# A change to a kernel

A Trainium2 kernel in raw Bass. Each change is traced through the code before it is run; then its result is given, and at the end why.

## The inputs

From the reference program:

~~~python
kernel_name = 'mk_gnn_resnorm_d4_gnn_r64_961fe4'
~~~

The reference program's inputs, by name, type and shape:

~~~text
x: float32 [50000, 256]
src: int32 [25000]
dst: int32 [25000]
edge_attr_64: float32 [25000, 64]
edge_weight: float32 [25000]
L0_gnn_W: float32 [512, 256]
L0_gnn_b: float32 [256]
L1_gnn_W: float32 [256, 256]
L1_gnn_A: float32 [1, 576]
L2_gnn_ln6_g: float32 [256]
L2_gnn_ln6_b: float32 [256]
L2_gnn_W6: float32 [256, 256]
L2_gnn_b6: float32 [256]
L2_gnn_ln7_g: float32 [256]
L2_gnn_ln7_b: float32 [256]
L2_gnn_W7: float32 [256, 256]
L2_gnn_b7: float32 [256]
L2_gnn_Wp: float32 [256, 256]
L2_gnn_bp: float32 [256]
L3_gnn_W1: float32 [256, 256]
L3_gnn_att_src1: float32 [4, 64]
L3_gnn_att_dst1: float32 [4, 64]
L3_gnn_b1: float32 [256]
L3_gnn_W2: float32 [256, 256]
L3_gnn_att_src2: float32 [4, 64]
L3_gnn_att_dst2: float32 [4, 64]
L3_gnn_b2: float32 [256]
~~~

## The kernel

This version passes the check below. Parts that the changes do not touch are left out, as marked.

~~~python
from contextlib import ExitStack
import concourse.bass as bass
from concourse import mybir
F32 = mybir.dt.float32
BF16 = mybir.dt.bfloat16
I32 = mybir.dt.int32
ALU = mybir.AluOpType
ACT = mybir.ActivationFunctionType
AX = mybir.AxisListType
P = 128
D = 256
N = 50000
E = 25000
EDIM = 64
HEADS = 4
HID = D // HEADS
GT = 2
# ... lines 18 to 21 left out
NQ = NPAD // P
# ... lines 23 to 34 left out
BANK = 512
CHUNK = 9
NCHUNK = ETILES // CHUNK
def build(nc, a, out):
    ctx = ExitStack()
    with ctx:
        def sb(name, shape, dt=F32):
            return ctx.enter_context(nc.sbuf_tensor(name, shape, dt))
# ... lines 43 to 94 left out
class Phase:
# ... lines 96 to 108 left out
    def sb(self, name, shape, dt=F32):
        return self.ctx.enter_context(self.nc.sbuf_tensor(name + self.tag, shape, dt))
    def ps(self, name, shape, dt=F32):
        return self.ctx.enter_context(self.nc.psum_tensor(name + self.tag, shape, dt))
    def sem(self, name):
        s = self.nc.alloc_semaphore(name + self.tag)
        self.sems.append(s)
        return s
# ... lines 117 to 143 left out
        loads = [0]
# ... lines 145 to 258 left out
            g["t_" + name] = ctx.enter_context(nc.sbuf_tensor("tmp_" + name, shape, F32))
# ... lines 260 to 266 left out
        R = [EROWS, 2 * P]
        names = ("src", "dst", "prev", "next")
        ints = {k: ph.sb("i_" + k, R, I32) for k in names}
        rows = {k: ph.sb("r_" + k, R) for k in names}
# ... lines 271 to 280 left out
        before, total = ph.sb("beforehand", [EROWS, 4]), ph.sb("total", [P, 4])
# ... lines 282 to 470 left out
                        last_ = dve.tensor_scalar(diag[:, k, h, :], g["ident"][0:EROWS, 0:EROWS], wsides[:, k, h:h + 1], None, ALU.mult)
# ... lines 472 to 515 left out
                    last_ = dve.tensor_copy(g["wside"][:, :, k].rearrange("p (q h) -> p h q", h=2),
                                            pc[2][:, k, :].rearrange("p (h q) -> p h q", h=2)[:, :, 0:EROWS])
                dve.tensor_scalar(masks[:, 0:1], g["pidx"][:], 0.0, None, ALU.is_equal)
                link(dve.tensor_scalar(masks[:, 1:2], g["pidx"][:], float(P - 1), None, ALU.is_equal))
                link(dve.tensor_scalar(lane[:], g["wside"][:, :, 1], masks[:, 1:2], None, ALU.mult))
                link(dve.scalar_tensor_tensor(g["wlane"][:], g["wside"][:, :, 0], masks[:, 0:1], lane[:], ALU.mult, ALU.add))
# ... lines 522 to 537 left out
        hot = [ph.sb(f"hot{k}", [P, CHUNK, P]) for k in range(2)]
# ... lines 539 to 638 left out
                    dve.tensor_tensor(hot[c % 2][:], iotas, wide(g["slot"][:, c * CHUNK:(c + 1) * CHUNK], CHUNK),
                                      ALU.is_equal).then_inc(hotted, 1)
# ... lines 641 to 651 left out
                dve.tensor_tensor(g["dis2"][:], g["dis"][:], g["dis"][:], ALU.mult).then_inc(asked, 1)
# ... lines 653 to 699 left out
        self.eng, self.sem, self.base, self.n = eng, sem, 0, 0
    def mark(self, ins):
        self.n += 1
        ins.then_inc(self.sem, 1)
        return self.base + self.n
    def wait(self, mark):
        self.eng.wait_ge(self.sem, mark)
# ... lines 707 to 720 left out
    def tile(self, j, first=0):
        return bass.ds(self.count(GT, first + j), 1)
    def slot(self, ring):
        assert HALF % ring == 0
        return self.off % ring
# ... lines 726 to 728 left out
    def before(self):
        return Turn(self.i, self.off * 2 - 2)
def need(eng, sem, turn, back=0):
    n = turn.count(1, 1 - back)
    if isinstance(n, int) and n <= 0:
        return
    if not isinstance(n, int):
        assert PEEL * HALF + turn.off + 1 - back >= 1
    eng.wait_ge(sem, n)
def landed(eng, sems, turn, size):
    ring = len(sems)
    eng.wait_ge(sems[turn.slot(ring)], turn.turns(ring, size))
# ... lines 741 to 750 left out
def in_turn(eng, stages, steps=None, links=(0, 0), rounds=0):
    last = max(lag for lag, _, _ in stages)
    assert last < PEEL * SL
    def step(i, r):
        running = []
        for lag, kind, f in stages:
            if (r - lag) % 2 == kind and (not isinstance(i, int) or 0 <= i * SL + r - lag < NG):
                running.append(f(Turn(i, r - lag)))
        running = [f for f in running if f is not None]
        while running:
            running = [f for f in running if next(f, StopIteration) is not StopIteration]
    for k in range(PEEL):
        for r in range(SL):
            step(k, r)
    each = HALF * (links[0] + links[1]) + rounds
    with eng.Fori(PEEL, NIT) as i:
        if steps:
            start = steps.n
            steps.base, steps.n = start + (i - PEEL) * each, 0
        for r in range(SL):
            step(i, r)
        if steps:
            assert steps.n == each, (steps.n, each)
    if steps:
        steps.base, steps.n = start + (NIT - PEEL) * each, 0
    for r in range(last):
        step(NIT + r // SL, r % SL)
# ... lines 778 to 782 left out
def turn_over(pe, bank, x, ident):
    for c in range(2):
        for j in range(GT):
            last = pe.transpose(bank[:, c, j, :], x[:, j, c * P:(c + 1) * P], ident[:])
    return last
def times(pe, bank, xT, w, lo, hi, first=True):
# ... lines 789 to 798 left out
def moments(dve, steps, passed, y, st, mv):
    for j in range(GT):
        last = dve.bn_stats(st[:, j, :], y[:, j, :])
    mark = steps.mark(last)
# ... lines 803 to 806 left out
        last = dve.bn_aggr(mv[:, j, :], st[:, j, :])
    return last
def coefficients(dve, steps, std, mv, coef):
    mark = steps.mark(dve.reciprocal(coef[:, 0, :], std))
# ... lines 811 to 815 left out
        last = act.activation(out[:, j, 0:D], y[:, j, 0:D], ACT.Identity, scale=coef[:, 0, j:j + 1], bias=coef[:, 1, j:j + 1])
    return last
def carried(dve, steps, w, aT, prev, turn):
    for j in range(GT):
        p = prev[:, :, GT - 1, :] if j == 0 else aT[:, :, 0, :]
        for side in range(2):
            c = side * (P - 1)
            last = dve.scalar_tensor_tensor(aT[:, :, j, c:c + 1], p[:, :, c:c + 1], w[:, turn.tile(j), side], aT[:, :, j, c:c + 1],
                                            ALU.mult, ALU.add)
        if j == 0:
            mark = steps.mark(last)
            yield
            steps.wait(mark)
    return last
def sage_phase(nc, a, g):
    RG, R = 9, 3
    x = a["x"]
    with Phase(nc) as ph:
        row = [P, GT, D]
# ... lines 835 to 837 left out
        rows, xlo, xhi = ([ph.sb(f"{k}{s}", row) for s in range(RG)] for k in ("rows", "xlo", "xhi"))
        hot = [ph.sb(f"hot{s}", [P, GT, P]) for s in range(R)]
        aT, xT, hT = ([ph.sb(f"{k}{s}", [P, 2, GT, P]) for s in range(R)] for k in ("aT", "xT", "hT"))
# ... lines 841 to 849 left out
        pa = ph.ps("pa", [P, 2, GT, P])
        px = [ph.ps(f"px{e}", [P, 2, GT, P]) for e in range(2)]
        po = [ph.ps(f"po{e}", row) for e in range(2)]
# ... lines 853 to 856 left out
        hotted, summed, turned_a, carry_done = (ph.sem(n) for n in ("hotted", "summed", "turned_a", "carry_done"))
        turned, copied, product, rectified, squared, normed, added, spread, rooted, weighed, made, marked = (
# ... lines 859 to 861 left out
        with nc.Block() as block:
# ... lines 863 to 898 left out
            def _(pe):
                ident = g["ident"]
                def sums(t):
# ... lines 902 to 915 left out
                def products(e):
# ... lines 917 to 933 left out
            def _(act):
                def copies_a(t):
# ... lines 936 to 946 left out
                def relus(e):
# ... lines 948 to 959 left out
                def stds(e):
# ... lines 961 to 965 left out
                def outs(e):
# ... lines 967 to 976 left out
            def _(dve):
# ... lines 978 to 998 left out
                def carries(t):
# ... lines 1000 to 1003 left out
                def ys(e):
                    def f(t):
# ... lines 1006 to 1010 left out
                        mark = steps.mark(dve.tensor_scalar(least[e][s][:], norm[e][s][:], 1e-12, None, ALU.max))
                        yield
                        steps.wait(mark)
                        mark = steps.mark(dve.reciprocal(inv[e][s][:], least[e][s][:]))
# ... lines 1015 to 1025 left out
                def coefs(e):
# ... lines 1027 to 1051 left out
def edge_scores(nc, g, heads, src, beside):
# ... lines 1053 to 1057 left out
    with Phase(nc) as ph:
# ... lines 1059 to 1064 left out
        hot = [ph.sb(f"hot{k}", [P, CHUNK * P]) for k in range(2)]
        cols = ph.sb("cols", [P, nin, ETILES])
        rows = ph.sb("rows", [EROWS, nin, 2 * P])
# ... lines 1068 to 1084 left out
        with nc.Block() as block:
# ... lines 1086 to 1114 left out
            def _(pe):
                ident = g["ident"]
# ... lines 1117 to 1289 left out
class HiConvolutions:
    def __init__(self, ph, nc, g, banks):
        RG, R = 9, 3
        self.g, self.RG, self.R = g, RG, R
        row = [P, GT, D]
# ... lines 1295 to 1297 left out
        self.xT, self.zT = ([ph.sb(f"{k}{s}", [P, 2, GT, P]) for s in range(R)] for k in ("hT", "zT"))
        self.lane = Lane(ph, "hi", R)
        self.px, self.pz = (b.rearrange("p a (b i) -> p a b i", b=GT) for b in banks[0:2])
        self.po, self.po7 = banks[2:4]
# ... lines 1302 to 1308 left out
    def sync(self, sp):
        def loads(t):
# ... lines 1311 to 1320 left out
    def tensor(self, pe):
        g, R = self.g, self.R
# ... lines 1323 to 1326 left out
        def products(t):
            need(pe, self.copied, t)
            need(pe, self.biased, t, back=1)
            times(pe, self.po, self.xT[t.slot(R)], g["w6T"], 0, D).then_inc(self.product, 1)
        def transposes_z(t):
            need(pe, self.made, t)
            need(pe, self.copied_z, t, back=1)
            turn_over(pe, self.pz, self.z[t.slot(R)], g["ident"]).then_inc(self.turned_z, 1)
# ... lines 1335 to 1339 left out
    def scalar(self, act):
        g, R, lane = self.g, self.R, self.lane
        def copies(t):
            need(act, self.turned, t)
            need(act, self.product, t, back=R)
            act.activation(self.xT[t.slot(R)][:], self.px, ACT.Copy).then_inc(self.copied, 1)
        def relus(t):
            s = t.slot(R)
            need(act, self.biased, t)
            act.activation(self.t[s][:], self.t[s][:], ACT.Relu).then_inc(self.rectified, 1)
        def stds(t):
# ... lines 1351 to 1353 left out
        def outs(t):
# ... lines 1355 to 1359 left out
        def copies_z(t):
            need(act, self.turned_z, t)
            need(act, self.product7, t, back=R)
            act.activation(self.zT[t.slot(R)][:], self.pz, ACT.Copy).then_inc(self.copied_z, 1)
        def relus7(t):
            s = t.slot(R)
            need(act, self.biased7, t)
            act.activation(self.t7[s][:], self.t7[s][:], ACT.Relu).then_inc(self.rectified7, 1)
        in_turn(act, [(13, 1, relus7), (10, 1, copies_z), (8, 1, outs), (6, 1, stds), (4, 1, relus), (1, 1, copies)])
    def vector(self, dve):
        g, R, RG, lane = self.g, self.R, self.RG, self.lane
        steps = Steps(dve, self.step)
        def biases(t):
# ... lines 1373 to 1378 left out
        def ys(t):
# ... lines 1380 to 1387 left out
            last.then_inc(self.added, 1)
# ... lines 1389 to 1392 left out
        def coefs(t):
# ... lines 1394 to 1407 left out
        in_turn(dve, [(14, 1, ys7), (12, 1, biases7), (7, 1, coefs), (5, 1, ys), (3, 1, biases)], steps, links=(0, 2))
class HiFirstGat:
    def __init__(self, ph, nc, g, banks):
        R = 3
        self.g, self.R = g, R
        row = [P, GT, D]
# ... lines 1414 to 1417 left out
        self.po = banks[1:1 + GT]
# ... lines 1419 to 1421 left out
        self.p1s, self.p2s, self.scs = (tiled(g[k], NQ) for k in ("p1", "p2", "scores2"))
    def sync(self, sp):
        def loads(t):
# ... lines 1425 to 1432 left out
    def tensor(self, pe):
        g, R = self.g, self.R
        def transposes(t):
            need(pe, self.lifted, t)
            need(pe, self.copied, t, back=1)
            turn_over(pe, self.pv, self.ex[t.slot(R)], g["ident"]).then_inc(self.turned, 1)
        def products(t):
# ... lines 1440 to 1447 left out
    def scalar(self, act):
        g, R = self.g, self.R
        def elus(t):
# ... lines 1451 to 1454 left out
            act.activation(self.above[s][:], self.p[s][:], ACT.Relu).then_inc(self.exped, 1)
# ... lines 1456 to 1461 left out
        g, R = self.g, self.R
# ... lines 1463 to 1477 left out
class Batches:
# ... lines 1479 to 1491 left out
    def weights(self, dve, steps, turn):
        s = self.three(turn)
        if s:
            need(dve, self.rooted, turn)
            mark = steps.mark(dve.reciprocal(self.rstd[:, s, :], self.std[:, s, :]))
            yield
            steps.wait(mark)
# ... lines 1499 to 1504 left out
class HiLastGat:
    def __init__(self, ph, nc, g, banks):
        R, RG = 3, 9
        self.g, self.R, self.RG = g, R, RG
        row = [P, GT, D]
        self.passed, self.step = ph.sem("passed_hi"), ph.sem("vector_step_hi")
        self.p, self.ex, self.above, self.x3 = ([ph.sb(f"{k}{s}", row) for s in range(R)] for k in ("phi", "exhi", "abovehi", "x3hi"))
# ... lines 1512 to 1515 left out
        self.exped, self.lifted, self.added, self.made = (ph.sem(n + "_hi") for n in ("exped", "lifted", "added", "made"))
        self.ps, self.x3s = tiled(g["p2"], NQ), tiled(g["x3"], NQ)
# ... lines 1518 to 1524 left out
    def sync(self, sp):
        def loads(t):
# ... lines 1527 to 1533 left out
    def scalar(self, act):
        def elus(t):
# ... lines 1536 to 1539 left out
            act.activation(self.above[s][:], self.p[s][:], ACT.Relu).then_inc(self.exped, 1)
        def stds(t):
            self.stat.roots(act, t, self.g["eps"][:])
        def outs(t):
# ... lines 1544 to 1547 left out
    def vector(self, dve):
        R, stat = self.R, self.stat
        steps = Steps(dve, self.step)
        def ys(t):
# ... lines 1552 to 1558 left out
            dve.scalar_tensor_tensor(self.y[r][:], self.ex[s][:], -1.0, self.x3[s][:], ALU.add, ALU.add).then_inc(self.added, 1)
# ... lines 1560 to 1565 left out
        in_turn(dve, [(7, 1, weights), (3, 1, ys)], steps, links=(0, 1), rounds=3)
# ... lines 1567 to 1583 left out
def attention_phase(nc, g):
    RG, R = 9, 3
    with Phase(nc) as ph:
        row = [P, GT, D]
        passed, step, zeroed = ph.sem("passed"), ph.sem("vector_step"), ph.sem("zeroed")
        rows, xlo = ([ph.sb(f"{k}{s}", row) for s in range(RG)] for k in ("rows", "xlo"))
        ylo, zlo = ([ph.sb(f"{k}{s}", row) for s in range(R)] for k in ("ylo", "zlo"))
        hot = [ph.sb(f"hot{s}", [P, GT, P]) for s in range(R)]
        aT = [ph.sb(f"aT{s}", [P, 2, GT, P]) for s in range(R)]
        lo = Lane(ph, "lo", R)
        pa, po = ph.ps("pa", [P, 2, GT, P]), ph.ps("po", row)
        got, in_lo = (ph.ring(n, RG) for n in ("got", "in_lo"))
        out_lo = ph.ring("out_lo", R)
        hotted, summed, turned_a, carry_done, product, added_lo, made_lo = (
            ph.sem(n) for n in ("hotted", "summed", "turned_a", "carry_done", "product", "added_lo", "made_lo"))
        x1s, xzs = (tiled(g[k], NQ) for k in ("x1", "xz"))
        with nc.Block() as block:
            @block.gpsimd
            def _(pool):
                for m in range(PAIRS):
                    if m >= RG:
                        pool.wait_ge(summed, m - RG + 1)
# ... lines 1606 to 1617 left out
            def _(pe):
                def sums(t):
# ... lines 1620 to 1626 left out
                    last.then_inc(summed, 1)
                def product_lo(t):
                    need(pe, carry_done, t)
                    need(pe, added_lo, t, back=1)
                    times(pe, po, aT[t.slot(R)], g["w1T"], 0, D).then_inc(product, 1)
                in_turn(pe, [(4, 0, product_lo), (1, 0, sums)])
            @block.scalar
            def _(act):
                def copies_a(t):
# ... lines 1636 to 1638 left out
                    act.activation(aT[t.slot(R)][:], pa[:], ACT.Copy).then_inc(turned_a, 1)
# ... lines 1640 to 1650 left out
            def _(dve):
# ... lines 1652 to 1663 left out
                def carries(t):
# ... lines 1665 to 1667 left out
                    last.then_inc(carry_done, 1)
                def ys_lo(t):
# ... lines 1670 to 1673 left out
                    dve.tensor_tensor(ylo[s][:], po[:], xlo[t.slot(RG)][:], ALU.add).then_inc(added_lo, 1)
# ... lines 1675 to 1702 left out
def first_gcn_phase(nc, g):
    RG, R = 9, 3
    with Phase(nc) as ph:
        row = [P, GT, D]
        passed, step, zeroed = ph.sem("passed"), ph.sem("vector_step"), ph.sem("zeroed")
        rows, zin, yin, x1in = ([ph.sb(f"{k}{s}", row) for s in range(RG)] for k in ("rows", "zin", "yin", "x1in"))
        add, t_, r_, y6, z7 = ([ph.sb(f"{k}{s}", row) for s in range(R)] for k in ("add", "t", "r", "y6", "z7"))
        zh, x3, p1 = ([ph.sb(f"{k}{s}", row) for s in range(R)] for k in ("zh", "x3", "p1"))
        sc = [ph.sb(f"sc{s}", [P, GT, SCORES]) for s in range(R)]
        hot, own = ([ph.sb(f"{k}{s}", [P, GT, P]) for s in range(R)] for k in ("hot", "own"))
        aT, yT, xT = ([ph.sb(f"{k}{s}", [P, 2, GT, P]) for s in range(R)] for k in ("aT", "yT", "xT"))
        lo, hi = Lane(ph, "lo", R), Lane(ph, "hi", R)
        pa, py, px = (ph.ps(n, [P, 2, GT, P]) for n in ("pa", "py", "px"))
        po, po2 = ph.ps("po", row), ph.ps("po2", row)
        po3 = ph.ps("po3", [P, GT, BANK])
        got, in_z, in_y, in_x1 = (ph.ring(n, RG) for n in ("got", "in_z", "in_y", "in_x1"))
        out_y6, out_z7, out_x3, out_p1, out_sc = (ph.ring(n, R) for n in ("out_y6", "out_z7", "out_x3", "out_p1", "out_sc"))
        (hotted, summed, turned_a, carry_done, product_a, biased, rectified, added, made) = (
            ph.sem(n + "_lo") for n in ("hotted", "summed", "turned_a", "carry_done", "product", "biased", "rectified", "added", "made"))
        residual = ph.sem("residual")
        turned2, copied2, product2, joined, made_h, turned3, copied3, product3, rowed = (
            ph.sem(n + "_hi") for n in ("turned2", "copied2", "product2", "joined", "made", "turned3", "copied3", "product3", "rowed"))
        xzs, z7s, p1s = (tiled(g[k], NQ) for k in ("xz", "z7", "p1"))
        y6s, x3s, scs = tiled(g["y6"], NQ), tiled(g["x3"], NQ), tiled(g["scores"], NQ)
        with nc.Block() as block:
            @block.gpsimd
            def _(pool):
                for m in range(PAIRS):
                    if m >= RG:
                        pool.wait_ge(summed, m - RG + 1)
                    gathers(pool, rows[m % RG], g["xz"], g["srcpos"], m, got[m % RG])
            @block.sync
            def _(sp):
# ... lines 1736 to 1748 left out
                def store_x3(t):
                    need(sp, made_h, t)
                    store(sp, x3s, x3, out_x3, t, ETILES)
                def store_p1(t):
# ... lines 1753 to 1758 left out
            def _(pe):
                ident = g["ident"]
                def sums(t):
# ... lines 1762 to 1766 left out
                    for c in range(2):
                        for j in range(GT):
                            o, cs = pa[:, c, j, :], slice(c * P, (c + 1) * P)
                            pe.matmul(o, rows[r][:, j, cs], hot[s][:, j, :], start=True, stop=False)
                            last = pe.matmul(o, zin[r][:, j, cs], own[s][:, j, :], start=False, stop=True)
                    last.then_inc(summed, 1)
                def products_a(t):
                    need(pe, carry_done, t)
                    need(pe, biased, t, back=1)
                    times(pe, po, aT[t.slot(R)], g["w6T"], 0, D).then_inc(product_a, 1)
                def transposes2(t):
                    landed(pe, in_y, t, 16)
                    need(pe, copied2, t, back=1)
                    turn_over(pe, py, yin[t.slot(RG)], ident).then_inc(turned2, 1)
                def products2(t):
                    need(pe, copied2, t)
                    need(pe, joined, t, back=1)
                    times(pe, po2, yT[t.slot(R)], g["wpT"], 0, D).then_inc(product2, 1)
                def transposes3(t):
                    need(pe, made_h, t)
                    need(pe, copied3, t, back=1)
                    turn_over(pe, px, x3[t.slot(R)], ident).then_inc(turned3, 1)
                def products3(t):
                    need(pe, copied3, t)
                    need(pe, rowed, t, back=1)
                    times(pe, po3, xT[t.slot(R)], g["g1w"], 0, CW).then_inc(product3, 1)
                in_turn(pe, [(11, 1, products3), (9, 1, transposes3), (4, 1, products2), (4, 0, products_a), (2, 1, transposes2), (1, 0, sums)])
            @block.scalar
            def _(act):
                def copies_a(t):
# ... lines 1797 to 1799 left out
                    act.activation(aT[t.slot(R)][:], pa[:], ACT.Copy).then_inc(turned_a, 1)
                def copy(bank, buf, before, after, done):
                    def f(t):
                        need(act, before, t)
                        need(act, after, t, back=R)
                        act.activation(buf[t.slot(R)][:], bank[:], ACT.Copy).then_inc(done, 1)
                    return f
                def relu(src, dst, before, after, done):
                    def f(t):
# ... lines 1809 to 1811 left out
                        act.activation(dst[s][:], src[s][:], ACT.Relu).then_inc(done, 1)
# ... lines 1813 to 1824 left out
                def out_hi(t):
# ... lines 1826 to 1829 left out
                    scaled(act, x3[s], zh[s], hi.coef[s]).then_inc(made_h, 1)
                in_turn(act, [(10, 0, out_lo), (10, 1, copy(px, xT, turned3, product3, copied3)), (8, 1, out_hi), (8, 0, std(lo)),
                              (6, 1, std(hi)), (6, 0, relu(t_, r_, biased, added, rectified)),
                              (3, 1, copy(py, yT, turned2, product2, copied2)), (2, 0, copies_a)])
            @block.vector
            def _(dve):
                for s in range(R):
                    dve.memset(aT[s][:], 0.0)
                dve.memset(t_[0][:], 0.0).then_inc(zeroed, 1)
                dve.wait_ge(zeroed, 1)
                steps = Steps(dve, step)
                def hots(t):
                    s = t.slot(R)
                    need(dve, summed, t, back=R)
                    for j in range(GT):
                        dve.tensor_scalar(own[s][:, j, :], g["ident"][:], g["dis2"][:, t.tile(j)], None, ALU.mult)
                        last = dve.tensor_scalar(hot[s][:, j, :], g["iota"][:], g["slot"][:, t.tile(j)], g["normk"][:, t.tile(j)],
                                                 ALU.is_equal, ALU.mult)
                    last.then_inc(hotted, 1)
                def addends(t):
# ... lines 1850 to 1852 left out
                    steps.mark(last)
                def carries(t):
                    need(dve, turned_a, t)
                    need(dve, carry_done, t, back=1)
                    last = yield from carried(dve, steps, g["wside"], aT[t.slot(R)], aT[t.before().slot(R)], t)
                    last.then_inc(carry_done, 1)
                def biases(t):
                    s = t.slot(R)
                    need(dve, product_a, t)
                    need(dve, rectified, t, back=R)
                    dve.tensor_tensor(t_[s][:], po[:], add[s][:], ALU.add).then_inc(biased, 1)
                def ys(t):
                    s = t.slot(R)
                    need(dve, rectified, t)
                    freed(dve, out_y6, t, 16)
                    need(dve, made, t, back=R)
                    for j in range(GT):
                        last = dve.scalar_tensor_tensor(y6[s][:, j, :], zin[t.slot(RG)][:, j, :], g["inv2"][:, t.tile(j)], r_[s][:, j, :],
                                                        ALU.mult, ALU.add)
                    last.then_inc(added, 1)
                    yield
                    need(dve, added, t)
                    last = yield from moments(dve, steps, passed, y6[s], lo.st[s], lo.mv[s])
                    last.then_inc(lo.spread, 1)
                def coefs(lane):
                    def f(t):
                        s = t.slot(R)
                        need(dve, lane.rooted, t)
                        last = yield from coefficients(dve, steps, lane.std[s][:], lane.mv[s], lane.coef[s])
                        last.then_inc(lane.weighed, 1)
                    return f
                def residuals(t):
                    s = t.slot(R)
                    landed(dve, in_x1, t, 16)
                    need(dve, made_h, t, back=R)
                    for j in range(GT):
                        last = dve.scalar_tensor_tensor(zh[s][:, j, :], x1in[t.slot(RG)][:, j, :], g["k2"][:, t.tile(j)], g["bpw"][:],
                                                        ALU.mult, ALU.add)
                    last.then_inc(residual, 1)
                def joins(t):
                    s = t.slot(R)
                    need(dve, product2, t)
                    need(dve, residual, t)
                    dve.tensor_tensor(zh[s][:], po2[:], zh[s][:], ALU.add).then_inc(joined, 1)
                    yield
                    need(dve, joined, t)
                    last = yield from moments(dve, steps, passed, zh[s], hi.st[s], hi.mv[s])
                    last.then_inc(hi.spread, 1)
                def p1s_(t):
                    s = t.slot(R)
                    need(dve, product3, t)
                    freed(dve, out_p1, t, 16)
                    freed(dve, out_sc, t, 16)
                    dve.tensor_copy(sc[s][:], po3[:, :, D:CW])
                    dve.tensor_tensor(p1[s][:], po3[:, :, 0:D], g["gb1"][:].rearrange("p (a c) -> p a c", a=1).to_broadcast([P, GT, D]), ALU.add).then_inc(rowed, 1)
                in_turn(dve, [(12, 1, p1s_), (9, 0, coefs(lo)), (7, 1, coefs(hi)), (7, 0, ys), (5, 1, joins), (3, 1, residuals), (5, 0, biases), (3, 0, addends), (3, 0, carries),
                              (0, 0, hots)],
                        steps, links=(4, 2))
def second_gcn_phase(nc, g):
    RG, R = 9, 3
    with Phase(nc) as ph:
# ... lines 1914 to 1930 stand in the diff
                                "copied2", "product2", "joined", "made", "turned3", "copied3", "product3", "rowed"))
        xzs, z7s, p1s = (tiled(g[k], NQ) for k in ("xz", "z7", "p1"))
        y6s, x3s, scs = tiled(g["y6"], NQ), tiled(g["x3"], NQ), tiled(g["scores"], NQ)
        with nc.Block() as block:
            @block.gpsimd
            def _(pool):
                for m in range(PAIRS):
                    if m >= RG:
                        pool.wait_ge(summed, m - RG + 1)
                    gathers(pool, rows[m % RG], g["z7"], g["srcpos"], m, got[m % RG])
# ... lines 1941 to 1947 stand in the diff
                    need(sp, residual, t, back=RG)
                    load(sp, xzs, x2in, in_x2, t, 0)
                def store_x3(t):
                    need(sp, made, t)
                    store(sp, x3s, x3, out_x3, t, 0)
                def store_p1(t):
# ... lines 1954 to 1960 stand in the diff
                ident = g["ident"]
# ... lines 1962 to 1978 stand in the diff
                    need(pe, added, t)
                    need(pe, copied2, t, back=1)
                    turn_over(pe, py, y7[t.slot(R)], ident).then_inc(turned2, 1)
                def products2(t):
                    need(pe, copied2, t)
                    need(pe, joined, t, back=1)
                    times(pe, po2, yT[t.slot(R)], g["wpT"], 0, D).then_inc(product2, 1)
                def transposes3(t):
                    need(pe, made, t)
                    need(pe, copied3, t, back=1)
                    turn_over(pe, px, x3[t.slot(R)], ident).then_inc(turned3, 1)
                def products3(t):
# ... lines 1991 to 2004 stand in the diff
                        need(act, after, t, back=R)
                        act.activation(buf[t.slot(R)][:], bank[:], ACT.Copy).then_inc(done, 1)
                    return f
# ... lines 2008 to 2015 stand in the diff
                    act.activation(lane.std[s][:], lane.mv[s][:, :, 1], ACT.Sqrt, bias=g["eps"][:]).then_inc(lane.rooted, 1)
                def outs(t):
                    s = t.slot(R)
                    need(act, lane.weighed, t)
# ... lines 2020 to 2031 stand in the diff
                def hots(t):
# ... lines 2033 to 2039 stand in the diff
                def addends(t):
                    s = t.slot(R)
                    for j in range(GT):
# ... lines 2043 to 2063 stand in the diff
                    need(dve, made, t, back=R)
                    for j in range(GT):
                        last = dve.scalar_tensor_tensor(z_[s][:, j, :], x2in[t.slot(RG)][:, j, :], g["inv2"][:, t.tile(j)], g["bpw"][:],
                                                        ALU.mult, ALU.add)
                    last.then_inc(residual, 1)
                def joins(t):
                    s = t.slot(R)
                    need(dve, product2, t)
                    need(dve, residual, t)
                    dve.tensor_tensor(z_[s][:], po2[:], z_[s][:], ALU.add).then_inc(joined, 1)
                    yield
                    need(dve, joined, t)
                    last = yield from moments(dve, steps, passed, z_[s], lane.st[s], lane.mv[s])
                    last.then_inc(lane.spread, 1)
                def coefs(t):
                    s = t.slot(R)
                    need(dve, lane.rooted, t)
                    last = yield from coefficients(dve, steps, lane.std[s][:], lane.mv[s], lane.coef[s])
                    last.then_inc(lane.weighed, 1)
                def p1s_(t):
                    s = t.slot(R)
                    need(dve, product3, t)
                    freed(dve, out_p1, t, 16)
# ... lines 2087 to 2093 stand in the diff
    with Phase(nc) as ph:
        row = [P, GT, D]
        passed, step, zeroed = ph.sem("passed"), ph.sem("vector_step"), ph.sem("zeroed")
        rows = [ph.sb(f"rows{s}", row) for s in range(RG)]
        plo = [ph.sb(f"plo{s}", row) for s in range(R)]
        hot = [ph.sb(f"hot{s}", [P, GT, P]) for s in range(R)]
        ag, u, m_ = ([ph.sb(f"{k}{s}", row) for s in range(R)] for k in ("ag", "u", "m"))
        own = [ph.sb(f"own{s}", [P, GT, HEADS]) for s in range(R)]
        ex, above, v = ([ph.sb(f"{k}{s}", row) for s in range(R)] for k in ("ex", "above", "v"))
        pg = ph.ps("pg", [P, GT, BANK])
        got = ph.ring("got", RG)
        in_lo = ph.ring("in_lo", R)
        hotted, sized, summed, carry_done, joined, exped, lifted = (
            ph.sem(n) for n in ("hotted", "sized", "summed", "carry_done", "joined", "exped", "lifted"))
        ps = tiled(g["p1"], NQ)
        vT = [ph.sb(f"vT_{s}", [P, 2, GT, P]) for s in range(R)]
        p2 = [ph.sb(f"p2_{s}", row) for s in range(R)]
        sc = [ph.sb(f"sc_{s}", [P, GT, SCORES]) for s in range(R)]
        pv = ph.ps("pv", [P, 2, GT, P])
        po = ph.ps("po", [P, GT, BANK])
        out_p2, out_sc = (ph.ring(n, R) for n in ("out_p2", "out_sc"))
        turned, copied, product, rowed = (
            ph.sem(n) for n in ("turned", "copied", "product", "rowed"))
        p2s, scs = tiled(g["p2"], NQ), tiled(g["scores2"], NQ)
        def heads(x):
            return x.rearrange("p j (h c) -> p (j h) c", h=HEADS)
        def per_head(x):
            return x.rearrange("p j h -> p (j h)").unsqueeze(2).to_broadcast([P, GT * HEADS, HID])
        def twice(x):
            return x[:].rearrange("p (a c) -> p a c", a=1).to_broadcast([P, GT, D])
        with nc.Block() as block:
            @block.gpsimd
            def _(pool):
                table = g["p1"]
                for m in range(PAIRS):
                    if m >= RG:
                        pool.wait_ge(summed, m - RG + 1)
                    gathers(pool, rows[m % RG], table, g["srcpos"], m, got[m % RG])
            @block.sync
            def _(sp):
                def load_lo(t):
                    need(sp, joined, t, back=R)
                    load(sp, ps, plo, in_lo, t, 0)
# ... lines 2137 to 2140 left out
                in_turn(sp, [(0, 0, load_lo), (10, 0, stores)])
                all_stored(sp, out_p2, out_sc)
            @block.tensor
            def _(pe):
                def sums(t):
                    s, r = t.slot(R), t.slot(RG)
                    need(pe, hotted, t)
                    need(pe, carry_done, t, back=1)
                    need(pe, sized, t, back=1)
                    for j in range(GT):
                        pe.matmul(pg[:, j, 0:D], hot[s][:, j, :], rows[r][:, j, :], start=True, stop=True)
                        ins = pe.matmul(pg[:, j, D:D + HEADS], hot[s][:, j, :], g["aself"][:, t.tile(j), :].rearrange("p a h -> p (a h)"),
                                        start=True, stop=True)
                    ins.then_inc(summed, 1)
                def transposes(t):
                    need(pe, lifted, t)
                    need(pe, copied, t, back=1)
                    turn_over(pe, pv, v[t.slot(R)], g["ident"]).then_inc(turned, 1)
                def products(t):
                    need(pe, copied, t)
                    need(pe, rowed, t, back=1)
                    times(pe, po, vT[t.slot(R)], g["g2w"], 0, CW).then_inc(product, 1)
                in_turn(pe, [(8, 0, products), (6, 0, transposes), (1, 0, sums)])
            @block.scalar
            def _(act):
                def elus(t):
# ... lines 2167 to 2170 left out
                    act.activation(above[s][:], u[s][:], ACT.Relu).then_inc(exped, 1)
# ... lines 2172 to 2177 left out
            def _(dve):
# ... lines 2179 to 2191 left out
                def carries(t):
                    s, before = t.slot(R), t.before().slot(R)
                    need(dve, summed, t)
                    need(dve, carry_done, t, back=1)
                    mark = steps.mark(dve.scalar_tensor_tensor(ag[s][:, 0, :], ag[before][:, GT - 1, :], g["wlane"][:, t.tile(0)], pg[:, 0, 0:D],
                                                               ALU.mult, ALU.add))
                    dve.tensor_scalar(own[s][:], pg[:, :, D:D + HEADS], 1.0, None, ALU.add).then_inc(sized, 1)
                    yield
                    steps.wait(mark)
                    dve.scalar_tensor_tensor(ag[s][:, 1, :], ag[s][:, 0, :], g["wlane"][:, t.tile(1)], pg[:, 1, 0:D],
                                             ALU.mult, ALU.add).then_inc(carry_done, 1)
                def joins(t):
# ... lines 2204 to 2207 left out
                    mark = steps.mark(dve.tensor_tensor(heads(m_[s][:]), heads(plo[s][:]), per_head(own[s][:]), ALU.mult))
                    yield
                    steps.wait(mark)
                    dve.tensor_tensor(u[s][:], m_[s][:], ag[s][:], ALU.add).then_inc(joined, 1)
# ... lines 2212 to 2216 left out
                def p2s_(t):
# ... lines 2218 to 2222 left out
                    dve.tensor_tensor(p2[s][:], po[:, :, 0:D], twice(g["gb2"]), ALU.add).then_inc(rowed, 1)
                in_turn(dve, [(9, 0, p2s_), (5, 0, lifts), (3, 0, joins), (2, 0, carries), (0, 0, hots)], steps, links=(2, 0))
def last_gat_phase(nc, g):
    RG, R = 9, 3
    SCATTER = 9
    with Phase(nc) as ph:
        row = [P, GT, D]
        passed, step, zeroed = ph.sem("passed"), ph.sem("vector_step"), ph.sem("zeroed")
        rows = [ph.sb(f"rows{s}", row) for s in range(RG)]
        plo = [ph.sb(f"plo{s}", row) for s in range(R)]
        hot = [ph.sb(f"hot{s}", [P, GT, P]) for s in range(R)]
        ag, u, m_ = ([ph.sb(f"{k}{s}", row) for s in range(R)] for k in ("ag", "u", "m"))
        own = [ph.sb(f"own{s}", [P, GT, HEADS]) for s in range(R)]
        ex, above, v = ([ph.sb(f"{k}{s}", row) for s in range(R)] for k in ("ex", "above", "v"))
        pg = ph.ps("pg", [P, GT, BANK])
        got = ph.ring("got", RG)
        in_lo = ph.ring("in_lo", R)
        hotted, sized, summed, carry_done, joined, exped, lifted = (
            ph.sem(n) for n in ("hotted", "sized", "summed", "carry_done", "joined", "exped", "lifted"))
        ps = tiled(g["p2"], NQ)
        x3s = tiled(g["x3"], NQ)
        x3 = [ph.sb(f"x3_{s}", row) for s in range(R)]
# ... lines 2245 to 2248 left out
        added, made = (ph.sem(n) for n in ("added", "made"))
# ... lines 2250 to 2253 left out
        with nc.Block() as block:
            @block.gpsimd
            def _(pool):
# ... lines 2257 to 2262 left out
                for m in range(PAIRS):
                    if m >= RG:
                        pool.wait_ge(summed, m - RG + 1)
# ... lines 2266 to 2281 left out
            def _(pe):
                def sums(t):
# ... lines 2284 to 2291 left out
                    ins.then_inc(summed, 1)
                in_turn(pe, [(1, 0, sums)])
            @block.scalar
            def _(act):
                def elus(t):
# ... lines 2297 to 2300 left out
                    act.activation(above[s][:], u[s][:], ACT.Relu).then_inc(exped, 1)
                def stds(t):
                    stat.roots(act, t, g["eps"][:])
                def outs(t):
# ... lines 2305 to 2309 left out
            def _(dve):
# ... lines 2311 to 2323 left out
                def carries(t):
                    s, before = t.slot(R), t.before().slot(R)
                    need(dve, summed, t)
                    need(dve, carry_done, t, back=1)
                    mark = steps.mark(dve.scalar_tensor_tensor(ag[s][:, 0, :], ag[before][:, GT - 1, :], g["wlane"][:, t.tile(0)], pg[:, 0, 0:D],
                                                               ALU.mult, ALU.add))
                    dve.tensor_scalar(own[s][:], pg[:, :, D:D + HEADS], 1.0, None, ALU.add).then_inc(sized, 1)
                    yield
                    steps.wait(mark)
                    dve.scalar_tensor_tensor(ag[s][:, 1, :], ag[s][:, 0, :], g["wlane"][:, t.tile(1)], pg[:, 1, 0:D],
                                             ALU.mult, ALU.add).then_inc(carry_done, 1)
                def joins(t):
# ... lines 2336 to 2339 left out
                    mark = steps.mark(dve.tensor_tensor(heads(m_[s][:]), heads(plo[s][:]), per_head(own[s][:]), ALU.mult))
                    yield
                    steps.wait(mark)
                    dve.tensor_tensor(u[s][:], m_[s][:], ag[s][:], ALU.add).then_inc(joined, 1)
                def ys(t):
# ... lines 2345 to 2351 left out
                    dve.scalar_tensor_tensor(y[r][:], v[s][:], -1.0, x3[s][:], ALU.add, ALU.add).then_inc(added, 1)
# ... lines 2353 to 2380 left out
~~~

## The check

Each version is built for the chip and then run in the instruction-level simulator with its race detector on. The run must end, and the outputs must be finite and agree with the reference within bounds. A version can fail by a data race, a semaphore race, a deadlock, NaN or inf, wrong values, a read of memory that it has not written, or a refusal by the build. The simulator fills memory that was never written with NaN and refuses most reads of bytes that still belong to an earlier tile.

## Change 1, to the kernel above

~~~diff
--- before.py
+++ after.py
@@ -1914,17 +1914,18 @@
         row = [P, GT, D]
         passed, step, zeroed = ph.sem("passed"), ph.sem("vector_step"), ph.sem("zeroed")
         rows, zin, y6in, x2in = ([ph.sb(f"{k}{s}", row) for s in range(RG)] for k in ("rows", "zin", "y6in", "x2in"))
-        add, t_, r_, y7, z_, x3, p1 = ([ph.sb(f"{k}{s}", row) for s in range(R)] for k in ("add", "t", "r", "y7", "z", "x3", "p1"))
+        add, t_, y7, z_, x3, p1 = ([ph.sb(f"{k}{s}", row) for s in range(R)] for k in ("add", "t", "y7", "z", "x3", "p1"))
         sc = [ph.sb(f"sc{s}", [P, GT, SCORES]) for s in range(R)]
-        hot, own = ([ph.sb(f"{k}{s}", [P, GT, P]) for s in range(R)] for k in ("hot", "own"))
+        hot = [ph.sb(f"hot{s}", [P, GT, P]) for s in range(R)]
+        ag, u = ([ph.sb(f"{k}{s}", row) for s in range(R)] for k in ("ag", "u"))
         aT, yT, xT = ([ph.sb(f"{k}{s}", [P, 2, GT, P]) for s in range(R)] for k in ("aT", "yT", "xT"))
         lane = Lane(ph, "lo", R)
-        pa, py, px = (ph.ps(n, [P, 2, GT, P]) for n in ("pa", "py", "px"))
-        po, po2 = ph.ps("po", row), ph.ps("po2", row)
+        pu, py, px = (ph.ps(n, [P, 2, GT, P]) for n in ("pu", "py", "px"))
+        pg, po, po2 = (ph.ps(n, row) for n in ("pg", "po", "po2"))
         po3 = ph.ps("po3", [P, GT, BANK])
         got, in_z, in_y6, in_x2 = (ph.ring(n, RG) for n in ("got", "in_z", "in_y6", "in_x2"))
         out_x3, out_p1, out_sc = (ph.ring(n, R) for n in ("out_x3", "out_p1", "out_sc"))
-        residual = ph.sem("residual")
+        residual, turned_u, selfed = (ph.sem(n) for n in ("residual", "turned_u", "selfed"))
         (hotted, summed, turned_a, carry_done, product, biased, rectified, added, turned2, copied2, product2, joined, made, turned3,
          copied3, product3, rowed) = (
             ph.sem(n) for n in ("hotted", "summed", "turned_a", "carry_done", "product", "biased", "rectified", "added", "turned2",
@@ -1941,7 +1942,7 @@
             @block.sync
             def _(sp):
                 def loads(t):
-                    need(sp, summed, t, back=RG)
+                    need(sp, selfed, t, back=RG)
                     load(sp, z7s, zin, in_z, t, 0)
                     need(sp, added, t, back=RG)
                     load(sp, y6s, y6in, in_y6, t, 0)
@@ -1954,7 +1955,7 @@
                     need(sp, rowed, t)
                     store(sp, p1s, p1, out_p1, t, 0)
                     store(sp, scs, sc, out_sc, t, 0)
-                in_turn(sp, [(0, 0, loads), (15, 0, store_x3), (19, 0, store_p1)])
+                in_turn(sp, [(0, 0, loads), (17, 0, store_x3), (21, 0, store_p1)])
                 all_stored(sp, out_x3, out_p1, out_sc)
             @block.tensor
             def _(pe):
@@ -1962,17 +1963,17 @@
                 def sums(t):
                     s, r = t.slot(R), t.slot(RG)
                     landed(pe, got, t, 16 * GT)
-                    landed(pe, in_z, t, 16)
                     need(pe, hotted, t)
+                    need(pe, carry_done, t, back=1)
+                    for j in range(GT):
+                        last = pe.matmul(pg[:, j, :], hot[s][:, j, :], rows[r][:, j, :], start=True, stop=True)
+                    last.then_inc(summed, 1)
+                def transposes_u(t):
+                    need(pe, selfed, t)
                     need(pe, turned_a, t, back=1)
-                    for c in range(2):
-                        for j in range(GT):
-                            cs = slice(c * P, (c + 1) * P)
-                            pe.matmul(pa[:, c, j, :], rows[r][:, j, cs], hot[s][:, j, :], start=True, stop=False)
-                            last = pe.matmul(pa[:, c, j, :], zin[r][:, j, cs], own[s][:, j, :], start=False, stop=True)
-                    last.then_inc(summed, 1)
+                    turn_over(pe, pu, u[t.slot(R)], ident).then_inc(turned_u, 1)
                 def products(t):
-                    need(pe, carry_done, t)
+                    need(pe, turned_a, t)
                     need(pe, biased, t, back=1)
                     times(pe, po, aT[t.slot(R)], g["w7T"], 0, D).then_inc(product, 1)
                 def transposes2(t):
@@ -1991,14 +1992,14 @@
                     need(pe, copied3, t)
                     need(pe, rowed, t, back=1)
                     times(pe, po3, xT[t.slot(R)], g["g1w"], 0, CW).then_inc(product3, 1)
-                in_turn(pe, [(17, 0, products3), (15, 0, transposes3), (10, 0, products2), (8, 0, transposes2), (4, 0, products), (1, 0, sums)])
+                in_turn(pe, [(19, 0, products3), (17, 0, transposes3), (12, 0, products2), (10, 0, transposes2), (6, 0, products), (4, 0, transposes_u),
+                             (1, 0, sums)])
             @block.scalar
             def _(act):
                 def copies_a(t):
-                    need(act, summed, t)
+                    need(act, turned_u, t)
                     need(act, product, t, back=R)
-                    need(act, carry_done, t, back=2)
-                    act.activation(aT[t.slot(R)][:], pa[:], ACT.Copy).then_inc(turned_a, 1)
+                    act.activation(aT[t.slot(R)][:], pu[:], ACT.Copy).then_inc(turned_a, 1)
                 def copy(bank, buf, before, after, done):
                     def f(t):
                         need(act, before, t)
@@ -2008,8 +2009,7 @@
                 def relus(t):
                     s = t.slot(R)
                     need(act, biased, t)
-                    need(act, added, t, back=R)
-                    act.activation(r_[s][:], t_[s][:], ACT.Relu).then_inc(rectified, 1)
+                    act.activation(t_[s][:], t_[s][:], ACT.Relu).then_inc(rectified, 1)
                 def stds(t):
                     s = t.slot(R)
                     need(act, lane.spread, t)
@@ -2020,12 +2020,12 @@
                     freed(act, out_x3, t, 16)
                     need(act, turned3, t, back=R)
                     scaled(act, x3[s], z_[s], lane.coef[s]).then_inc(made, 1)
-                in_turn(act, [(16, 0, copy(px, xT, turned3, product3, copied3)), (14, 0, outs), (12, 0, stds),
-                              (9, 0, copy(py, yT, turned2, product2, copied2)), (6, 0, relus), (2, 0, copies_a)])
+                in_turn(act, [(18, 0, copy(px, xT, turned3, product3, copied3)), (16, 0, outs), (14, 0, stds),
+                              (11, 0, copy(py, yT, turned2, product2, copied2)), (8, 0, relus), (5, 0, copies_a)])
             @block.vector
             def _(dve):
                 for s in range(R):
-                    dve.memset(aT[s][:], 0.0)
+                    dve.memset(ag[s][:], 0.0)
                 dve.memset(t_[0][:], 0.0).then_inc(zeroed, 1)
                 dve.wait_ge(zeroed, 1)
                 steps = Steps(dve, step)
@@ -2033,7 +2033,6 @@
                     s = t.slot(R)
                     need(dve, summed, t, back=R)
                     for j in range(GT):
-                        dve.tensor_scalar(own[s][:, j, :], g["ident"][:], g["dis2"][:, t.tile(j)], None, ALU.mult)
                         last = dve.tensor_scalar(hot[s][:, j, :], g["iota"][:], g["slot"][:, t.tile(j)], g["norm"][:, t.tile(j)],
                                                  ALU.is_equal, ALU.mult)
                     last.then_inc(hotted, 1)
@@ -2043,21 +2042,35 @@
                         last = dve.scalar_tensor_tensor(add[s][:, j, :], g["c7"][:], g["share"][:, t.tile(j)], g["b7"][:], ALU.mult, ALU.add)
                     steps.mark(last)
                 def carries(t):
-                    need(dve, turned_a, t)
+                    s, before = t.slot(R), t.before().slot(R)
+                    need(dve, summed, t)
                     need(dve, carry_done, t, back=1)
-                    last = yield from carried(dve, steps, g["wside"], aT[t.slot(R)], aT[t.before().slot(R)], t)
-                    last.then_inc(carry_done, 1)
+                    need(dve, selfed, t, back=2)
+                    mark = steps.mark(dve.scalar_tensor_tensor(ag[s][:, 0, :], ag[before][:, GT - 1, :], g["wlane"][:, t.tile(0)], pg[:, 0, :],
+                                                               ALU.mult, ALU.add))
+                    yield
+                    steps.wait(mark)
+                    dve.scalar_tensor_tensor(ag[s][:, 1, :], ag[s][:, 0, :], g["wlane"][:, t.tile(1)], pg[:, 1, :],
+                                             ALU.mult, ALU.add).then_inc(carry_done, 1)
+                    yield
+                    need(dve, carry_done, t)
+                    landed(dve, in_z, t, 16)
+                    need(dve, turned_u, t, back=R)
+                    for j in range(GT):
+                        last = dve.scalar_tensor_tensor(u[s][:, j, :], zin[t.slot(RG)][:, j, :], g["dis2"][:, t.tile(j)], ag[s][:, j, :],
+                                                        ALU.mult, ALU.add)
+                    last.then_inc(selfed, 1)
                 def biases(t):
                     s = t.slot(R)
                     need(dve, product, t)
-                    need(dve, rectified, t, back=R)
+                    need(dve, added, t, back=R)
                     dve.tensor_tensor(t_[s][:], po[:], add[s][:], ALU.add).then_inc(biased, 1)
                 def ys(t):
                     s = t.slot(R)
                     need(dve, rectified, t)
                     landed(dve, in_y6, t, 16)
                     need(dve, turned2, t, back=R)
-                    dve.tensor_tensor(y7[s][:], r_[s][:], y6in[t.slot(RG)][:], ALU.add).then_inc(added, 1)
+                    dve.tensor_tensor(y7[s][:], t_[s][:], y6in[t.slot(RG)][:], ALU.add).then_inc(added, 1)
                 def residuals(t):
                     s = t.slot(R)
                     landed(dve, in_x2, t, 16)
@@ -2087,7 +2100,7 @@
                     freed(dve, out_sc, t, 16)
                     dve.tensor_copy(sc[s][:], po3[:, :, D:CW])
                     dve.tensor_tensor(p1[s][:], po3[:, :, 0:D], g["gb1"][:].rearrange("p (a c) -> p a c", a=1).to_broadcast([P, GT, D]), ALU.add).then_inc(rowed, 1)
-                in_turn(dve, [(18, 0, p1s_), (13, 0, coefs), (11, 0, joins), (9, 0, residuals), (7, 0, ys), (5, 0, biases), (3, 0, addends), (3, 0, carries),
+                in_turn(dve, [(20, 0, p1s_), (15, 0, coefs), (13, 0, joins), (11, 0, residuals), (9, 0, ys), (7, 0, biases), (5, 0, addends), (2, 0, carries),
                               (0, 0, hots)], steps, links=(4, 0))
 def first_gat_phase(nc, g):
     RG, R = 9, 3
~~~

### Trace

1. The hunks in order.
- Allocation: `r_` and `own` go. `ag` and `u` (three `row` tiles each) come, `pa` becomes `pu`, `pg` is a new PSUM tensor, and semaphores `turned_u` and `selfed` are new.
- sp: zin reload waits on `selfed`; store lags become 17 and 21.
- pe: `sums` writes `pg` in natural layout, `transposes_u` is new, `products` waits `turned_a`; lags move.
- act: `copies_a` reads `pu`; relu is in place on `t_`; lags move.
- dve: memset goes to `ag`; the `own` write is dropped; `carries` is rewritten with `wlane` and `dis2`; `biases` waits `added`; `ys` reads `t_`; lags move.

2. PSUM. `pu, py, px` are 2*2*128*4 = 2048 bytes, one bank each. `pg, po, po2` are 2*256*4 = 2048 bytes, one bank each. `po3` is 2*512*4 = 4096 bytes, two banks. The sum is 3+3+2 = 8 banks, exactly 16 KiB. Does another PSUM tensor live at the same time? The printed allocations go through `ph.ps`, per phase; the lines of `build` are left out. Nothing printed exceeds eight.

3. SBUF. Removed: 3*2 KiB + 3*1 KiB = 9 KiB. Added: 6*2 = 12 KiB. The phase holds 72 (four 9-rings) + 36 (six 3-rings) + 3 (hot) + 12 + 18 = 141 KiB plus `sc` and one lane. `first_gcn_phase` holds 72 + 30 + 18 + 6 + 18 = 144 KiB plus `sc` and two lanes beside the same `g`. The new phase is smaller, so space closes.

4. Mathematics. Old `pa[:, c, j, :]` was rows.T @ hot, features by slots. New `pe.matmul(pg[:, j, :], hot[s][:, j, :], rows[r][:, j, :])` gives hot.T @ rows, slots by features. Both j groups share one bank with `start=True`; the second clears bits, not data, and neither accumulates further, so the Trainium skill's PSUM page leaves j = 0 intact. `u = zin*dis2 + ag` uses `dis2[:, tile]` per partition, the diagonal that `own` held. `turn_over` then writes `pu[:, c, j, :]` from `u[:, j, c*P:(c+1)*P]`, the layout that `times` takes from `aT`.

5. Carry. `carried` added `wside[.., side]` times the previous column 0 or 127. `wlane` is `wside` side 0 masked at partition 0 plus side 1 masked at partition 127, so the weights agree. It is written in a preparation phase, and `scalar_tensor_tensor(g["wlane"]...)` names those bytes. Does the result differ because the old carry took the self term of the previous tile along? The old value is larger by w*dis2*z of the carried row. The GAT phases carry only `ag` and add each tile's own row after it, with the same weights, so the self row belongs to the final tile. For the old form also to be right, the partial row's self term must contribute nothing; the `dis2` definition is left out. Under that, old and new agree.

6. First trips of the carry. `before()` at off 0 gives off -1, slot 2. `ag[2]` is zeroed by `dve.memset(ag[s][:], 0.0)` and `dve.wait_ge(zeroed, 1)` follows. At t=0: `wait carry_done` with n=0 and `selfed` with n=-1 are dropped. At t=2, `selfed` >= 1. At t=3, slot 0 is overwritten: `selfed` >= 2 proves u(0), u(1) done, and `carry_done` >= 3 proves carries(1) has read `ag[0][:, 1]`. Both closed.

7. Global schedule, each stage at r = 2t + lag. sums 2t+1 waits hots 2t and carry_done(t-1) at 2t. carries 2t+2 waits summed at 2t+1, turned_u(t-3) at 2t-2. transposes_u 2t+4 waits selfed 2t+2, turned_a(t-1) 2t+3. copies_a 2t+5 waits 2t+4 and product(t-3) at 2t. products 2t+6 waits 2t+5 and biased(t-1) at 2t+5. biases 2t+7 waits 2t+6 and added(t-3) at 2t+3. relus 2t+8, ys 2t+9, transposes2 2t+10 with copied2(t-1) at 2t+9, copy 2t+11, products2 2t+12 with joined(t-1) at 2t+11, joins 2t+13, stds 2t+14, coefs 2t+15, outs 2t+16, transposes3 2t+17 with copied3(t-1) at 2t+16, copy 2t+18, products3 2t+19 with rowed(t-1) at 2t+18, p1s_ 2t+20, store 2t+21. Each wait points to an earlier r, so no cycle arises. sp: loads at 2t wait `selfed`, `added`, `residual` of t-9, at most 2t-7.

8. Reuse. `pg`: the next `sums` waits `carry_done`, which rides on the second read; the first read was waited for by `steps.wait(mark)`. `pu`: `turned_a` back 1. `aT`: `product` back 3. `u`: `turned_u` back 3. `hot`: `summed` back 3. `rows`: pool waits `summed`, and only `sums` reads them. `zin`: read only by the `u` operation, and sp waits `selfed` back 9. Each `in_z` ring semaphore is raised again only after `selfed(t-9)`, which followed its own wait.

9. In-place relu. `t_[s]` is written by biases(t), by relu after `biased`, and read by ys after `rectified`. biases(t+3) waits `added(t)`, which also proves relu done. Closed.

10. `add[s]`: addends only marks and is now at lag 5, away from carries at even r. Who orders addends(t) before biases(t) at 2t+7? At r = 2t+6 carries(t+2) waits a later mark of the same semaphore. For the last two turns carries(t+2) does not exist. At r = 2t+5, addends is a plain function, run while the list is formed, before the generators. joins(t-4) then passes through `moments`, whose mark is later; its wait sits in the left-out lines 803 to 806, but `link`-style use of `mark` and the printed `Steps` count match it. For t=0 to 3 carries(t+2) covers. Overwriting `add[s]` by addends(t+3) at 2t+11 follows ys(t) at 2t+9, which waits `rectified`, hence `biased`.

11. Counts. Marks per turn: addends 1, carries 1, moments 1, coefs 1 = 4, as `links=(4, 0)` says. `last < PEEL * SL`: HALF is a multiple of 9, so with SL = 2*HALF a product above the old 19 is at least 36, above 21. `need` with off -10 and back 3: 18-10+1-3 = 6, at least 1.

12. Operand rules. Each carry operation has one PSUM tensor input, `pg`, with SBUF `ag` and a [P,1] scalar; all start at partition 0. The `u` operation is all SBUF. The transposes are float32 into PSUM. Legal.

13. Weighing. No certain fault was found. The riskiest new access is the `ag[s]` overwrite and the `pg` reuse, closed by `need(dve, selfed, t, back=2)` and `need(pe, carry_done, t, back=1)`. What remains is the unseen `dis2` at carried rows and PSUM filled to exactly eight banks. The forecast is that the version passes.

Verdict before the run: it passes the check (chance of passing: 87 in 100).

### Result

The version passed the check. It also gave the right result on a Trainium2 chip.

## Why change 1 passed

A near version was refused by the build:

~~~text
AssertionError: ran out of SBUF while allocating tensor xT2_9 (dt.float32[128, 2, 2, 128]); need 2048B, have 1824B (base=227520, top=229344)
  line 89, in build: second_gcn_phase(nc, g)
  line 1921, in second_gcn_phase: aT, yT, xT = ([ph.sb(f"{k}{s}", [P, 2, GT, P]) for s in range(R)] for k in ("aT", "yT", "xT"))
  line 1921, in <genexpr>: aT, yT, xT = ([ph.sb(f"{k}{s}", [P, 2, GT, P]) for s in range(R)] for k in ("aT", "yT", "xT"))
  line 110, in sb: return self.ctx.enter_context(self.nc.sbuf_tensor(name + self.tag, shape, dt))
~~~

From that version to this one:

~~~diff
--- before.py
+++ after.py
@@ -1915,5 +1915,5 @@
         passed, step, zeroed = ph.sem("passed"), ph.sem("vector_step"), ph.sem("zeroed")
         rows, zin, y6in, x2in = ([ph.sb(f"{k}{s}", row) for s in range(RG)] for k in ("rows", "zin", "y6in", "x2in"))
-        add, t_, r_, y7, z_, x3, p1 = ([ph.sb(f"{k}{s}", row) for s in range(R)] for k in ("add", "t", "r", "y7", "z", "x3", "p1"))
+        add, t_, y7, z_, x3, p1 = ([ph.sb(f"{k}{s}", row) for s in range(R)] for k in ("add", "t", "y7", "z", "x3", "p1"))
         sc = [ph.sb(f"sc{s}", [P, GT, SCORES]) for s in range(R)]
         hot = [ph.sb(f"hot{s}", [P, GT, P]) for s in range(R)]
@@ -2010,6 +2010,5 @@
                     s = t.slot(R)
                     need(act, biased, t)
-                    need(act, added, t, back=R)
-                    act.activation(r_[s][:], t_[s][:], ACT.Relu).then_inc(rectified, 1)
+                    act.activation(t_[s][:], t_[s][:], ACT.Relu).then_inc(rectified, 1)
                 def stds(t):
                     s = t.slot(R)
@@ -2065,5 +2064,5 @@
                     s = t.slot(R)
                     need(dve, product, t)
-                    need(dve, rectified, t, back=R)
+                    need(dve, added, t, back=R)
                     dve.tensor_tensor(t_[s][:], po[:], add[s][:], ALU.add).then_inc(biased, 1)
                 def ys(t):
@@ -2072,5 +2071,5 @@
                     landed(dve, in_y6, t, 16)
                     need(dve, turned2, t, back=R)
-                    dve.tensor_tensor(y7[s][:], r_[s][:], y6in[t.slot(RG)][:], ALU.add).then_inc(added, 1)
+                    dve.tensor_tensor(y7[s][:], t_[s][:], y6in[t.slot(RG)][:], ALU.add).then_inc(added, 1)
                 def residuals(t):
                     s = t.slot(R)
~~~

The place that decided is SBUF. One `row` tile takes 2*256*4 = 2048 bytes per partition. The change adds six (`ag`, `u`: 12288 bytes) and drops `own` (3*1024 = 3072). The near version kept `r_`, so it grew by 9216 bytes, and the message names `xT2_9`: "need 2048B, have 1824B", short by 224. The deciding rule, that every tile must fit below the top, comes from the message.

`add, t_, y7, z_, x3, p1` without `r_` frees 6144 bytes. By the message's base, `xT2` then starts at 227520 - 6144 = 221376 and ends at 223424, which leaves 5920 bytes for `Lane`. Its size is not printed; the passed build shows that it fits.

When `r_` was dropped, the reuse waits moved with it. Relu now writes `t_[s]` in place and `ys` reads `t_[s]`, so the last reader of a slot is `ys`. `need(dve, added, t, back=R)` in `biases` holds the overwrite until `ys` of three turns before is done. With the old wait on `rectified`, no wait in `biases` would name that read; such a version was not run. `need(act, added, t, back=R)` could go, since the relu waits `biased`, which already follows `added`.

The trace in hindsight. The forecast was right. Step 3 decided it: its 141 KiB against 144 KiB for `first_gcn_phase` recounts correctly, and the near version, with `r_`, would stand at 147. It rests on left-out lines for `Lane` and for what else is allocated. Step 9 closed the in-place relu with the right wait.

Step 5 is false where it says "the `dis2` definition is left out": `dve.tensor_tensor(g["dis2"][:], g["dis"][:], g["dis"][:], ALU.mult)` is printed; what is not printed is `dis`. Its equality of old and new carry stayed a guess; the pass settles only that the values stay within bounds. Step 10 leaned on the unseen wait in `moments`, and step 11 on the unprinted `SL`, `HALF` and `PEEL`. The accepted build settles the eight PSUM banks of step 2.

To carry over. When a change adds rings to a nearly full SBUF phase and pays for them by making a step work in place, total the phase in bytes against the fullest phase that builds, and check that the slot's overwrite now waits for the last reader of the merged buffer.
